# A change to a kernel

A Trainium2 kernel in raw Bass. Each change is traced through the code before it is run; then its result is given, and at the end why.

## The inputs

From the reference program:

~~~python
kernel_name = 'mk_conv_seq_d4_conv_nchw512_r2_819ffb'
~~~

The reference program's inputs, by name, type and shape:

~~~text
x: float32 [64, 256, 14, 14]
L0_conv_bn1_g: float32 [256]
L0_conv_bn1_b: float32 [256]
L0_conv_bn1_m: float32 [256]
L0_conv_bn1_v: float32 [256]
L0_conv_w_qkv_dw: float32 [256, 1, 3, 3]
L0_conv_w_qkv_pw: float32 [768, 256]
L0_conv_rel_table: float32 [169, 4]
L0_conv_w_out_dw: float32 [256, 1, 3, 3]
L0_conv_w_out_pw: float32 [256, 256]
L0_conv_bn2_g: float32 [256]
L0_conv_bn2_b: float32 [256]
L0_conv_bn2_m: float32 [256]
L0_conv_bn2_v: float32 [256]
L0_conv_w_mlp: float32 [256, 256]
L1_conv_gn_w: float32 [256]
L1_conv_gn_b: float32 [256]
L1_conv_qkv_w: float32 [768, 256]
L1_conv_qkv_b: float32 [768]
L1_conv_proj_w: float32 [256, 256]
L1_conv_proj_b: float32 [256]
L2_conv_norm_w: float32 [256]
L2_conv_norm_b: float32 [256]
L2_conv_qkv_w: float32 [768, 256]
L2_conv_qkv_b: float32 [768]
L2_conv_proj_w: float32 [256, 256]
L2_conv_proj_b: float32 [256]
L3_conv_gamma: float32 [256]
L3_conv_beta: float32 [256]
L3_conv_wq: float32 [256, 256]
L3_conv_bq: float32 [256]
L3_conv_wk: float32 [256, 256]
L3_conv_bk: float32 [256]
L3_conv_wv: float32 [256, 256]
L3_conv_bv: float32 [256]
L3_conv_wo: float32 [256, 256]
L3_conv_bo: float32 [256]
~~~

## The kernel

This version passes the check below. Parts that the changes do not touch are left out, as marked.

~~~python
import numpy as np
import concourse.bass as bass
from concourse import mybir
from contextlib import ExitStack
F32 = mybir.dt.float32
F32R = mybir.dt.float32r
I32 = mybir.dt.int32
ACT = mybir.ActivationFunctionType
ALU = mybir.AluOpType
AX = mybir.AxisListType
IMAGES, CH, SIDE = 64, 256, 14
TOK = SIDE * SIDE
HALF = TOK // 2
PAIRS = IMAGES // 2
# ... lines 15 to 20 stand in the diff
H0, D0 = 4, CH // 4
SCALE0 = D0 ** -0.5
H2, D2 = 8, CH // 8
SCALE2 = D2 ** -0.5
# ... lines 25 to 35 left out
L0_T, L0_O = (21, 22), (23, 24)
LOAD_RES = 23
# ... lines 38 to 55 stand in the diff
    "dw1": (128, KC, 9), "frac": (128, 6),
    "q0": (128, KC, CH), "k0": (128, KC, CH), "v0": (128, KC, CH), "bias0": (HALF, 8, T7),
    "dw2": (128, KC, 9), "o0": (128, KC, CH), "mlp0": (128, KC, CH),
    "gn1_w": (128, 4), "gn1_b": (128, 4), "group32": (128, 128), "group8": (128, 128),
# ... lines 60 to 68 left out
W_PARTS = {"kvb1": CH}
W_EARLY = ("k1", "q1", "v1", "vb1_rep", "p1", "q2", "k2", "v2", "vb2", "q3", "k3", "v3", "o3", "vb3", "qb3_rep")
SPLIT = {"kv1": 2 * CH, "q1": CH, "q2": CH, "k2": CH, "v2": CH, "v3": CH + 2, "q3": CH}
def build(nc, a):
    ctx = ExitStack()
    with ctx:
        def sb(name, shape, dt=F32):
            return ctx.enter_context(nc.sbuf_tensor(name, shape, dt))
        def sem(name):
            return ctx.enter_context(nc.semaphore(name))
        class Count:
            def __init__(self, name, per):
                self.sem, self.per = sem(name), per
            def at(self, p, k):
                return p * self.per + k
        class Bank:
            def __init__(self, name, tensor, uses):
                self.t = tensor
                self.before, fills, reads = {}, 0, 0
                self.first = uses[0][0]
                for use, f, r in uses:
                    self.before[use] = (fills, reads, f, r)
                    fills, reads = fills + f, reads + r
                self.filled, self.emptied = Count(name + "_filled", fills), Count(name + "_emptied", reads)
            def full(self, p, use):
                fills, _, f, _ = self.before[use]
                return self.filled.at(p, fills + f)
            def free(self, p, use):
                return self.emptied.at(p, self.before[use][1])
            def read(self, p, use):
                _, reads, _, r = self.before[use]
                return self.emptied.at(p, reads + r)
        def psum(name):
            return ctx.enter_context(nc.psum_tensor(name, [128, 512], F32))
# ... lines 103 to 106 left out
        ws = {name: sb(f"ws_{name}", [128, 2, KC, columns], F32R) for name, columns in SPLIT.items()}
# ... lines 108 to 111 left out
        qb2s = sb("qb2s", [128, KC])
        pb2 = sb("pb2", [128, KC])
        qu3 = sb("qu3", [128, KC])
        ob3 = sb("ob3", [128, KC])
        bqk3 = sb("bqk3", [HALF, 1])
        x_in = sb("x_in", [128, KC, N2])
        with ExitStack() as early:
# ... lines 119 to 127 stand in the diff
        yr = sb("yr", [128, KC, 2, 2, 64])
        q0 = sb("q0", [128, 2, N2])
        k0 = sb("k0", [128, 2, 2, 2 * T7])
        v0 = sb("v0", [128, 2, 2, 128])
        s0 = sb("s0", [HALF, 2, 8, T7])
        m0 = sb("m0", [HALF, 2, 8])
        d0 = sb("d0", [HALF, 2, 8])
# ... lines 135 to 142 stand in the diff
        xs1 = sb("xs1", [128, 2, KC, N2], F32R)
# ... lines 144 to 153 left out
        x2 = sb("x2", [128, KC, N2])
        x2b = sb("x2b", [128, KC, N2])
        xn2 = sb("xn2", [128, KC, N2])
        xs2 = sb("xs2", [128, 2, KC, N2], F32R)
# ... lines 158 to 167 stand in the diff
        x3 = sb("x3", [128, KC, N2])
        xn3 = sb("xn3", [128, KC, N2])
        xs3 = sb("xs3", [128, 2, KC, N2], F32R)
# ... lines 171 to 200 left out
        gn = {1: GroupNorm(1), 2: GroupNorm(2), 3: GroupNorm(3)}
        def uses(*names, reads=1):
            return [(name, 1, reads) for name in names]
# ... lines 204 to 220 stand in the diff
        bn_steps = sem("bn_steps")
        fold_filled = sem("fold_filled")
        early_high, early_steps = sem("early_high"), sem("early_steps")
# ... lines 224 to 234 left out
        k_exp_done = Count("k_exp_done", 4)
        k_rsum = Count("k_rsum", 4)
        k_scaled = Count("k_scaled", 4)
# ... lines 238 to 244 stand in the diff
        l3_rsum = Count("l3_rsum", 2)
# ... lines 246 to 252 stand in the diff
            with eng.Fori(LAST_LAG + 1, PAIRS - 1) as t:
# ... lines 254 to 256 left out
        def pair_of(t, u, start):
            if start % SLOTS != u:
                return None
            p = t - start // SLOTS
            return p if not isinstance(t, int) or 0 <= p < PAIRS else None
# ... lines 262 to 268 left out
        def has_before(p):
            return not isinstance(p, int) or p > 0
        def of_image(i):
            return slice(i * TOK, (i + 1) * TOK)
        def of_tile(i, tc):
            return slice(i * TOK + tc * HALF, i * TOK + (tc + 1) * HALF)
        def of_chunk(m):
            return slice(128 * m, 128 * (m + 1))
# ... lines 277 to 287 stand in the diff
            def parts(name, k, src, at=0):
                columns = slice(at, at + src.shape[-1])
                return ws[name][:, 0, k, columns], ws[name][:, 1, k, columns], src
            for k in range(KC):
                yield parts("kv1", k, w["k1"][:, k])
                for name in ("q1", "q2", "k2", "v2"):
                    yield parts(name, k, w[name][:, k])
# ... lines 295 to 301 stand in the diff
        FOLDS = 6
# ... lines 303 to 325 left out
                        sp.wait_ge(bank_b.emptied.sem, bank_b.free(p, "pw0"))
# ... lines 327 to 331 left out
                        sp.wait_ge(bank_c.emptied.sem, bank_c.read(p, "out1"))
                        alone()
                        if has_before(p):
                            sp.wait_ge(bank_n.emptied.sem, bank_n.read(p - 1, "proj1"))
# ... lines 336 to 339 left out
                        sp.wait_ge(bank_n.emptied.sem, bank_n.read(p, "proj1"))
# ... lines 341 to 353 left out
        def _(pool):
# ... lines 355 to 384 left out
            def normalized(p, n, bank, src, dst):
                t = gn[n]
                weight, bias = w[f"gn{n}_w"], w[f"gn{n}_b"]
                link = linker(pool, t.steps, p, 0)
                pool.wait_ge(bank.emptied.sem, bank.read(p, "gn"))
                pool.wait_ge(t.done.sem, t.done.at(p, 0))
                link(g.tensor_tensor(t.t[:], t.group[:, 0], t.group[:, 0], ALU.mult))
                link(g.tensor_tensor(t.v[:], t.group[:, 1], t.t[:], ALU.subtract))
                alone()
                link(g.tensor_scalar(t.v[:], t.v[:], 0.0, EPS, ALU.max, ALU.add))
                alone()
                link(g.tensor_scalar(t.half[:], t.v[:], -0.5, None, ALU.mult))
                alone()
                link(g.tensor_scalar(t.y[:].bitcast(I32), t.v[:].bitcast(I32), -0.5, MAGIC, ALU.mult, ALU.add))
                for _ in range(NEWTON):
                    link(g.tensor_tensor(t.t[:], t.y[:], t.y[:], ALU.mult))
                    link(g.tensor_tensor(t.t[:], t.t[:], t.half[:], ALU.mult))
                    alone()
                    link(g.tensor_scalar(t.t[:], t.t[:], 1.5, None, ALU.add))
                    link(g.tensor_tensor(t.y[:], t.y[:], t.t[:], ALU.mult))
                link(g.tensor_tensor(t.scale[:], t.y[:], weight[:], ALU.mult))
                link(g.tensor_tensor(t.t[:], t.group[:, 0], t.scale[:], ALU.mult))
                link(g.tensor_tensor(t.shift[:], bias[:], t.t[:], ALU.subtract))
                for c in range(KC):
                    for i in range(2):
                        j = 2 * c + i
                        alone()
                        g.tensor_scalar(dst[:, c, of_image(i)], src[:, c, of_image(i)], t.scale[:, j:j + 1],
                                        t.shift[:, j:j + 1], ALU.mult, ALU.add).then_inc(t.done.sem, 1)
            def step(t):
                for u in range(SLOTS):
# ... lines 416 to 419 left out
                            pool.wait_ge(bank_a.emptied.sem, bank_a.free(p, "q0"))
# ... lines 421 to 431 left out
                        pool.wait_ge(bank_e.emptied.sem, bank_e.read(p, "v3"))
# ... lines 433 to 438 left out
                    for i in range(2):
                        p = pair_of(t, u, L3_S[i] + 1)
                        if p is not None:
                            pool.wait_ge(l3_rsum.sem, l3_rsum.at(p, i + 1))
                            for tc in range(2):
                                j = 2 * i + tc
                                alone()
# ... lines 446 to 461 stand in the diff
                            resize(p, c)
            run(pool, step)
        @block.scalar
        def _(act):
            s = nc.scalar
            act.wait_ge(weights_in, WEIGHTS)
            for n, (high, low, src) in enumerate(early_sources()):
                if n == PLAIN:
                    act.wait_ge(fold_filled, FOLDS)
                s.copy(high, src).then_inc(early_high, 1)
# ... lines 472 to 499 stand in the diff
                            act.wait_ge(x_loaded.sem, x_loaded.at(p, 16))
                            if has_before(p):
# ... lines 502 to 525 left out
                    for i in range(2):
# ... lines 527 to 531 left out
                        if p is not None:
                            act.wait_ge(bank_a.filled.sem, bank_a.full(p, f"t{i}"))
                            s.copy(pt0[:, i].rearrange("p m n -> p (m n)"), bank_a.t[:, 0:N2]).then_inc(bank_a.emptied.sem, 1)
                        p = pair_of(t, u, L0_O[i])
                        if p is not None:
# ... lines 537 to 543 stand in the diff
                        p = pair_of(t, u, L0_PW[c])
                        if p is not None:
                            act.wait_ge(bank_b.emptied.sem, bank_b.read(p, f"pw{c}"))
                            s.activation(act0[:, c], x1[:, c], ACT.Relu, scale=bn_scale[:, 2 + c:3 + c],
                                         bias=bn_shift[:, 2 + c:3 + c]).then_inc(act0_done.sem, 1)
# ... lines 549 to 562 left out
                    for i in range(2):
                        p = pair_of(t, u, L1_CTX[i])
                        if p is not None:
                            act.wait_ge(bank_c.filled.sem, bank_c.full(p, f"ctx{i}"))
                            act.wait_ge(q_rsum.sem, q_rsum.at(p, KC))
# ... lines 568 to 602 stand in the diff
                            act.wait_ge(bank_e.filled.sem, bank_e.full(p, f"v{j}"))
                            s.copy(v3t[:, j], bank_e.t[0:HALF, 0:CH + 1]).then_inc(bank_e.emptied.sem, 1)
# ... lines 605 to 626 left out
        def _(dve):
# ... lines 628 to 648 left out
            for n, (high, low, src) in enumerate(early_sources()):
                dve.wait_ge(early_high, n + 1 if n < PLAIN else PLAIN + FOLDED)
# ... lines 651 to 660 stand in the diff
                link = linker(dve, t.stat_steps, p, 8)
                dve.wait_ge(t.steps.sem, t.steps.at(p, 0))
                for j in range(4):
                    v.bn_stats(t.stats[:, j], src[:, j // 2, of_image(j % 2)]).then_inc(t.stat_steps.sem, 1)
# ... lines 665 to 671 left out
            def group_means(p, n, bank):
                t = gn[n]
                dve.wait_ge(bank.filled.sem, bank.full(p, "gn"))
                dve.wait_ge(t.steps.sem, t.steps.at(p, 0))
# ... lines 676 to 687 stand in the diff
                            dve.wait_ge(bank_a.filled.sem, bank_a.full(p, f"s{i}"))
                            dve.wait_ge(l0_probs.sem, l0_probs.at(p, 0))
                            v.tensor_tensor(s0[:, i].rearrange("p j n -> p (j n)"), bank_a.t[0:HALF, 0:8 * T7],
# ... lines 691 to 704 left out
                    for c in range(KC):
# ... lines 706 to 713 left out
                        if p is not None:
                            dve.wait_ge(bank_b.filled.sem, bank_b.full(p, f"mlp{c}"))
                            dve.wait_ge(act0_done.sem, act0_done.at(p, KC))
                            v.tensor_tensor(x1[:, c], bank_b.t[:, 0:N2], x1[:, c], ALU.add
                                            ).then_inc(bank_b.emptied.sem, 1)
                    p = pair_of(t, u, GN1[0])
                    if p is not None:
                        dve.wait_ge(bank_b.emptied.sem, bank_b.read(p, "mlp1"))
# ... lines 722 to 728 stand in the diff
                            dve.wait_ge(bank_c.filled.sem, bank_c.full(p, f"kv{j}"))
                            v.tensor_tensor(kv[:, j], bank_c.t[0:HALF, :], kvb1[:], ALU.add).then_inc(bank_c.emptied.sem, 1)
                            dve.wait_ge(bank_c.emptied.sem, bank_c.read(p, f"kv{j}"))
# ... lines 732 to 751 left out
                    for c in range(KC):
                        p = pair_of(t, u, L1_OUT[c])
                        if p is not None:
# ... lines 755 to 757 left out
                            v.scalar_tensor_tensor(out=x2[:, c], in0=bank_c.t[:, 0:N2], scalar=w["pb1"][:, c:c + 1],
                                                   in1=xn1[:, c], op0=ALU.add, op1=ALU.add
# ... lines 760 to 766 stand in the diff
                    if p is not None:
                        dve.wait_ge(bank_n.filled.sem, bank_n.full(p, "rt"))
                        v.tensor_copy(rt2[:], bank_n.t[0:H2, 0:N2]).then_inc(bank_n.emptied.sem, 1)
                    for i in range(2):
# ... lines 771 to 777 stand in the diff
                    for c in range(KC):
                        p = pair_of(t, u, L2_PROJ[c])
                        if p is not None:
                            dve.wait_ge(bank_n.filled.sem, bank_n.full(p, f"proj{c}"))
                            dve.wait_ge(hop_done.sem, hop_done.at(p, 16))
                            dve.wait_ge(gn[3].done.sem, gn[3].done.at(p, 0))
                            dve.wait_ge(out_ready.sem, out_ready.at(p, 0))
# ... lines 785 to 791 stand in the diff
                                dve.wait_ge(gn[n].high.sem, gn[n].high.at(p, c + 1))
                                v.tensor_tensor(dst[:, 1, c], src[:, c], dst[:, 0, c], ALU.subtract).then_inc(gn[n].low.sem, 1)
                    p = pair_of(t, u, GN2[0])
                    if p is not None:
                        dve.wait_ge(bank_c.emptied.sem, bank_c.read(p, "out1"))
# ... lines 797 to 810 stand in the diff
                            both = slice(2 * i, 2 * i + 2)
                            dve.wait_ge(bank_e.filled.sem, bank_e.full(p, f"s{i}"))
# ... lines 813 to 841 left out
                                        dve.wait_ge(bank_a.emptied.sem, bank_a.read(p - 1, "q1"))
# ... lines 843 to 855 left out
                                    dve.wait_ge(bank_b.emptied.sem, bank_b.free(p, "pw0"))
# ... lines 857 to 863 left out
        def _(pe):
            def mm(dst, lhsT, rhs, start, stop):
                return nc.tensor.matmul(dst, lhsT, rhs, start=start, stop=stop)
            def product(dst, lhsT, rhs, ks=KC):
                for k in range(ks):
                    ins = mm(dst, lhsT(k), rhs(k), k == 0, k == ks - 1)
                return ins
            def split_product(dst, lhsT, rhs):
                terms = [(k, a, b) for k in range(KC) for a, b in ((0, 0), (0, 1), (1, 0))]
                for k, a, b in terms:
                    ins = mm(dst, lhsT(a, k), rhs(b, k), (k, a, b) == terms[0], (k, a, b) == terms[-1])
                return ins
            eye = w["eye"]
            pe.wait_ge(weights_in, WEIGHTS)
            for m in range(KC):
                last = product(bank_a.t[:, m * CH:(m + 1) * CH], lambda k: w["v1"][:, k, of_chunk(m)], lambda k: w["p1"][:, k])
            last.then_inc(fold_filled, 1)
            product(ps_b[0:HALF, 0:CH], lambda k: w["vb1_rep"][:, k], lambda k: w["p1"][:, k]).then_inc(fold_filled, 1)
# ... lines 882 to 936 stand in the diff
                            pe.wait_ge(bank_a.emptied.sem, bank_a.free(p, f"q{c}"))
                            pe.wait_ge(conv1_steps.sem, conv1_steps.at(p, KC * 9))
                            product(bank_a.t[:, 0:N2], lambda k: w["q0"][:, k, of_chunk(c)],
# ... lines 940 to 985 left out
                                pe.wait_ge(bank_n.emptied.sem, bank_n.free(p - 2, "rt"))
# ... lines 987 to 1003 left out
                                          lambda b, k: ws["kv1"][:, b, k]).then_inc(bank_c.filled.sem, 1)
# ... lines 1005 to 1019 left out
                    for c in range(KC):
                        p = pair_of(t, u, L1_OUT[c])
                        if p is not None:
                            pe.wait_ge(bank_c.emptied.sem, bank_c.free(p, f"out{c}"))
                            for i in range(2):
                                last = product(bank_c.t[:, of_image(i)], lambda k: cx[:, i, k, of_chunk(c)],
                                               lambda k: qe[:, k, of_image(i)])
                            last.then_inc(bank_c.filled.sem, 1)
                    for c in range(KC):
# ... lines 1029 to 1059 stand in the diff
                        pe.wait_ge(bank_n.emptied.sem, bank_n.free(p, "rt"))
                        pe.wait_ge(rden_done.sem, rden_done.at(p, 1))
                        for j in range(4):
                            last = nc.tensor.transpose(bank_n.t[0:H2, j * HALF:(j + 1) * HALF], rden2[:, j],
                                                       eye[0:HALF, 0:HALF])
                        last.then_inc(bank_n.filled.sem, 1)
                    for i in range(2):
                        p = pair_of(t, u, L2_REP[i])
                        if p is not None:
                            pe.wait_ge(bank_n.emptied.sem, bank_n.free(p, f"rep{i}"))
                            for c in range(KC):
                                last = mm(bank_n.t[:, of_image(c)], w["heads"][:, c], rt2[:, of_image(i)], True, True)
                            last.then_inc(bank_n.filled.sem, 1)
                    for c in range(KC):
                        p = pair_of(t, u, L2_PROJ[c])
                        if p is not None:
                            pe.wait_ge(bank_n.emptied.sem, bank_n.free(p, f"proj{c}"))
                            product(bank_n.t[:, 0:N2], lambda k: w["p2"][:, k, of_chunk(c)], lambda k: a2[:, :, k]
                                    ).then_inc(bank_n.filled.sem, 1)
                    for j in range(4):
                        p = pair_of(t, u, L3_V[j])
                        if p is not None:
                            pe.wait_ge(bank_e.emptied.sem, bank_e.free(p, f"v{j}"))
                            pe.wait_ge(gn[3].low.sem, gn[3].low.at(p, KC))
                            split_product(bank_e.t[0:HALF, 0:CH + 2], lambda a, k: xs3[:, a, k, of_tile(j // 2, j % 2)],
                                          lambda b, k: ws["v3"][:, b, k]).then_inc(bank_e.filled.sem, 1)
# ... lines 1086 to 1128 left out
    at = np.linspace(0.0, SIDE - 1, R7, dtype=np.float32)[:6]
# ... lines 1130 to 1140 left out
    at = (r[:, None] - kr[None] + R7 - 1) * side + (c[:, None] - kc[None] + R7 - 1)
# ... lines 1142 to 1176 left out
~~~

## The check

Each version is built for the chip and then run in the instruction-level simulator with its race detector on. The run must end, and the outputs must be finite and agree with the reference within bounds. A version can fail by a data race, a semaphore race, a deadlock, NaN or inf, wrong values, a read of memory that it has not written, or a refusal by the build. The simulator fills memory that was never written with NaN and refuses most reads of bytes that still belong to an earlier tile. The race detector takes semaphore waits and drains, with what follows from them, as order. Queue order serves between TensorE's matmuls and transposes, except in the row-tile case below; on another engine it does not order a compute instruction's write after an earlier compute instruction's read, whatever the distance. It also counts as data races, when nothing orders them, two engines on one PSUM bank and 32-partition quadrant, reads included; two matmuls from different row tiles of one tiling mode into one bank and quadrant; and two Pool instructions in which different Q7 cores both read or both write the same 16 partitions, the cores being counted from each operand's start partition. A wait on an engine's compute instruction covers its earlier compute instructions. Most reads of SBUF or PSUM bytes last written under another tensor's name are refused, padding included.

## Change 1, to the kernel above

~~~diff
--- before.py
+++ after.py
@@ -15,6 +15,7 @@
 KC = CH // 128
 N2 = 2 * TOK
 PAD = SIDE + 2
+STEP = SIDE + 1
 EPS = 1e-5
 R7 = 7
 T7 = R7 * R7
@@ -38,18 +39,20 @@
 CONV2 = (25, 26, 26, 27, 28, 29, 29, 30, 30)
 L0_PW, L0_MLP = (31, 32), (34, 35)
 GN1 = (35, 36, 36, 39)
-L1_KV, L1_Q, L1_CTX, L1_OUT = (40, 41, 42, 43), (44, 45), (46, 47), (48, 49)
-GN2 = (49, 50, 50, 52)
-HOP = 62
-L2_QK = ((53, 54), (57, 58))
-L2_V = (55, 60)
-ATT = 55
+L1_KV, L1_Q, L1_CTX, L1_OUT = (40, 41, 41, 42), (43, 43), (44, 45), (46, 47)
+GN2 = (47, 48, 48, 51)
+HOP = 60
+L2_QK = ((52, 52), (54, 54))
+L2_V = (53, 55)
+ATT = 53
 UNITS = 2 * H2
-L2_RDEN, L2_RT, L2_REP, L2_PROJ = ATT + UNITS, 71, (72, 73), (73, 74)
-GN3 = (76, 77, 77, 79)
-HOP_OUT = 77
-L3_V, L3_Q, L3_S, L3_T, L3_O = (81, 82, 83, 84), (85, 86), (87, 88), (89, 90), (91, 92)
-STORE = 91
+HG = 4
+GROUPS = UNITS // HG
+L2_RDEN, L2_RT, L2_REP, L2_PROJ = 67, 69, (70, 71), (72, 73)
+GN3 = (73, 74, 74, 77)
+HOP_OUT = 75
+L3_V, L3_Q, L3_S, L3_T, L3_O = (78, 79, 80, 81), (82, 83), (84, 85), (86, 87), (88, 89)
+STORE = 89
 LAST_LAG = STORE // SLOTS
 W_SHAPES = {
     "bn_g": (128, 4), "bn_b": (128, 4), "bn_m": (128, 4), "bn_v": (128, 4),
@@ -119,9 +122,9 @@
             for name in W_EARLY:
                 w[name] = early.enter_context(nc.sbuf_tensor("w_" + name, list(W_SHAPES[name]), F32))
         x_res = sb("x_res", [128, KC, N2])
-        xpad = sb("xpad", [128, KC, 2 * PAD, PAD])
-        CR = 2 * PAD - 2
-        y1 = sb("y1", [128, KC, 2 * PAD, SIDE])
+        xpad = sb("xpad", [128, KC, 2 * STEP + 1, PAD])
+        CR = 2 * STEP - 1
+        y1 = sb("y1", [128, KC, 2 * STEP, SIDE])
         rs_d = sb("rs_d", [128, 2 * SIDE, 6])
         rs_x = sb("rs_x", [128, 2 * SIDE, R7])
         rs_e = sb("rs_e", [128, 2, 6, R7])
@@ -135,8 +138,8 @@
         r0 = sb("r0", [HALF, 2, 8])
         p0 = sb("p0", [HALF, 8, 2, 64])
         pt0 = sb("pt0", [128, 2, 2, TOK])
-        opad = sb("opad", [128, 2, 2 * PAD, PAD])
-        y2 = sb("y2", [128, KC, 2 * PAD, SIDE])
+        opad = sb("opad", [128, 2, 2 * STEP + 1, PAD])
+        y2 = sb("y2", [128, KC, 2 * STEP, SIDE])
         act0 = sb("act0", [128, KC, N2])
         x1 = sb("x1", [128, KC, N2])
         xn1 = sb("xn1", [128, KC, N2])
@@ -158,10 +161,10 @@
         q2 = sb("q2", [128, KC, N2])
         k2 = sb("k2", [128, KC, N2])
         v2 = sb("v2", [HALF, 2, 2, CH])
-        nm2 = sb("nm2", [HALF, 2, 2])
-        e2 = sb("e2", [HALF, 2, 2, TOK])
+        nm2 = sb("nm2", [HALF, HG, 2])
+        e2 = sb("e2", [HALF, HG, 2, TOK])
         den2 = sb("den2", [HALF, 4, H2])
-        pt2 = sb("pt2", [HALF, 2, 2, TOK])
+        pt2 = sb("pt2", [HALF, HG, 2, TOK])
         a2 = sb("a2", [128, 2, KC, TOK])
         rden2 = sb("rden2", [HALF, 4, H2])
         rt2 = sb("rt2", [H2, 2 * TOK])
@@ -204,17 +207,18 @@
         ps_b = psum("ps_b")
         bank_a = Bank("l0_attention", psum("ps_a"), [
             *uses("q0", "q1"), *uses("k", "v", reads=2), *uses("s0", "s1", "t0", "t1"), *uses("o0", "o1", reads=2)])
-        bank_b = Bank("l0_tail", ps_b, uses("pw0", "pw1", "mlp0", "mlp1"))
-        bank_n = Bank("l2_tail", ps_b, uses("rt", "rep0", "rep1", "proj0", "proj1"))
-        bank_c = Bank("l1_main", psum("ps_c"), [
-            *uses("gn", "kv0", "kv1", "kv2", "kv3"), *uses("q0", "q1", "ctx0", "ctx1", reads=2), *uses("out0", "out1")])
-        bank_d = Bank("l2_head", psum("ps_d"), uses("gn", "q0", "k0", "v0", "q1", "k1", "v1"))
+        bank_b = Bank("l0_tail", ps_b, uses("pw0", "pw1", "mlp0", "mlp1", "gn"))
+        bank_n = Bank("l2_tail", ps_b, uses("rt", "rep0", "rep1", "proj0", "proj1", "gn"))
+        bank_c = Bank("l1_and_l2_head", psum("ps_c"), [
+            *uses("kv0", "kv1", "kv2", "kv3"), *uses("q0", "q1", "ctx0", "ctx1", reads=2), *uses("out0", "out1"),
+            *uses("gn", "hq0", "hk0", "hv0", "hq1", "hk1", "hv1")])
         bank_e = Bank("l3_main", psum("ps_e"), [
-            *uses("gn", "v0", "v1", "v2", "v3", "q0", "q1"), *uses("s0", "s1", reads=2), *uses("t0", "t1"),
+            *uses("v0", "v1", "v2", "v3", "q0", "q1"), *uses("s0", "s1", reads=2), *uses("t0", "t1"),
             *uses("o0", "o1", reads=2)])
-        bank_s = Bank("l2_scores", psum("ps_s"), uses(*range(UNITS), reads=2))
-        bank_t = Bank("l2_turned", psum("ps_t"), uses(*range(UNITS)))
-        bank_o = Bank("l2_heads_out", psum("ps_o"), [(0, H2, 1), (1, H2, 1)])
+        ps_s = ctx.enter_context(nc.psum_tensor("ps_s", [128, HG, 512], F32))
+        bank_s = [Bank(f"l2_head{j}", ps_s[:, j], [
+            use for g in range(GROUPS) for use in (
+                (("s", g), 1, 2), (("t", g), 1, 1), *([(("o", g), 1, 1)] if j == 0 else []))]) for j in range(HG)]
         weights_in = sem("weights_in")
         consts_set = sem("consts_set")
         sp_held, pool_held, dve_held = sem("sp_held"), sem("pool_held"), sem("dve_held")
@@ -238,7 +242,7 @@
         q_less_steps = Count("q_less_steps", KC * 2)
         q_rsum = Count("q_rsum", KC)
         hop_done, out_ready = Count("hop_done", 16), Count("out_ready", 16)
-        max2_done = Count("max2_done", UNITS)
+        max2_done = Count("max2_done", UNITS // 2)
         rden_done = Count("rden_done", 1)
         l3_less_steps = Count("l3_less_steps", 2 * 3)
         r_ready = Count("r_ready", 2)
@@ -246,7 +250,7 @@
         p3_done = Count("p3_done", 4)
         stored = Count("stored", 16)
         block = ctx.enter_context(nc.Block())
-        splits = ((1, GN1, bank_c, xn1, xs1), (2, GN2, bank_d, xn2, xs2), (3, GN3, bank_e, xn3, xs3))
+        splits = ((1, GN1, bank_c, "q1", xn1, xs1), (2, GN2, bank_c, "hv1", xn2, xs2), (3, GN3, bank_e, "q1", xn3, xs3))
         def run(eng, step):
             for t in range(-1, LAST_LAG + 1):
                 step(t)
@@ -277,11 +281,11 @@
         def conv_images(tile, c):
             return tile[:, c].rearrange("p (i r) n -> p i r n", i=2)[:, :, 0:SIDE, :]
         def inside(tile, c):
-            return tile[:, c].rearrange("p (i r) n -> p i r n", i=2)[:, :, 1:SIDE + 1, 1:SIDE + 1]
+            return tile[:, c, 0:2 * STEP].rearrange("p (i r) n -> p i r n", i=2)[:, :, 1:SIDE + 1, 1:SIDE + 1]
         def window(tile, c, k):
             return tile[:, c, k // 3:k // 3 + CR, k % 3:k % 3 + SIDE]
         def turned(n):
-            return pt2[:, n % 2].rearrange("p c n -> p (c n)")
+            return pt2[:, n % HG].rearrange("p c n -> p (c n)")
         def of_fold(k):
             return slice(k * CH, (k + 1) * CH)
         def early_sources():
@@ -295,7 +299,7 @@
             for k in range(KC):
                 yield parts("kv1", k, bank_a.t[:, of_fold(k)], CH)
                 yield parts("q3", k, bank_c.t[:, of_fold(k)])
-                yield parts("v3", k, (bank_d, bank_e)[k].t[:, 0:CH + 2])
+                yield parts("v3", k, (bank_s[1], bank_e)[k].t[:, 0:CH + 2])
         WEIGHTS = 16 * len(W_SHAPES)
         CONSTS = 6
         BN_STEPS = 3 + 3 * NEWTON + 3 + 1
@@ -446,16 +450,18 @@
                                 g.tensor_scalar(e3[:, j], e3[:, j], r3[:, j:j + 1], None, ALU.mult).then_inc(p3_done.sem, 1)
                     p = pair_of(t, u, GN1[2])
                     if p is not None:
-                        pool.wait_ge(bank_c.emptied.sem, bank_c.free(p, "gn"))
-                        normalized(p, 1, bank_c, x1, xn1)
+                        if has_before(p):
+                            pool.wait_ge(bank_c.emptied.sem, bank_c.read(p - 1, "out1"))
+                        normalized(p, 1, bank_b, x1, xn1)
                     p = pair_of(t, u, GN2[2])
                     if p is not None:
                         pool.wait_ge(gn[2].low.sem, gn[2].low.at(p, 0))
-                        normalized(p, 2, bank_d, x2, xn2)
+                        normalized(p, 2, bank_c, x2, xn2)
                     p = pair_of(t, u, GN3[2])
                     if p is not None:
-                        pool.wait_ge(bank_e.emptied.sem, bank_e.free(p, "gn"))
-                        normalized(p, 3, bank_e, x3, xn3)
+                        if has_before(p):
+                            pool.wait_ge(bank_e.filled.sem, bank_e.full(p - 1, "s1"))
+                        normalized(p, 3, bank_n, x3, xn3)
                     for c in range(KC):
                         p = pair_of(t, u, RESIZE[c])
                         if p is not None:
@@ -472,28 +478,40 @@
             act.wait_ge(early_steps, EARLY_STEPS)
             act.wait_ge(bn_steps, BN_STEPS)
             act.wait_ge(consts_set, CONSTS)
+            def exp2(p, g, j):
+                i, h = g // 2, HG * (g % 2) + j
+                act.wait_ge(max2_done.sem, max2_done.at(p, 2 * g + j // 2 + 1))
+                for tc in range(2):
+                    s.activation(e2[:, j, tc], bank_s[j].t[0:HALF, of_image(tc)], ACT.Exp, bias=nm2[:, j, tc:tc + 1],
+                                 accum_out=den2[:, 2 * i + tc, h:h + 1]).then_inc(bank_s[j].emptied.sem, 1)
+            def turned2(p, g, j):
+                act.wait_ge(bank_s[j].filled.sem, bank_s[j].full(p, ("t", g)))
+                s.copy(turned(j), bank_s[j].t[0:HALF, 0:N2]).then_inc(bank_s[j].emptied.sem, 1)
             def step(t):
                 for u in range(SLOTS):
-                    for n in range(UNITS):
-                        p = pair_of(t, u, ATT + n + 1)
-                        if p is not None:
-                            act.wait_ge(bank_t.filled.sem, bank_t.full(p, n))
-                            if n > 1 or has_before(p):
-                                act.wait_ge(bank_o.filled.sem, bank_o.filled.at(p, n - 1))
-                            s.copy(turned(n), bank_t.t[0:HALF, 0:N2]).then_inc(bank_t.emptied.sem, 1)
-                    for n in range(UNITS):
-                        p = pair_of(t, u, ATT + n)
-                        if p is not None:
-                            i, h = n // H2, n % H2
-                            act.wait_ge(max2_done.sem, max2_done.at(p, n + 1))
-                            if n or has_before(p):
-                                act.wait_ge(bank_t.filled.sem, bank_t.filled.at(p, n - 1))
-                            if h == 0:
+                    for g in range(GROUPS):
+                        start = ATT + HG * g
+                        p = pair_of(t, u, start)
+                        if p is not None:
+                            if g % 2 == 0:
                                 act.wait_ge(rden_done.sem, rden_done.at(p, 0))
-                            for tc in range(2):
-                                s.activation(e2[:, n % 2, tc], bank_s.t[0:HALF, of_image(tc)], ACT.Exp,
-                                             bias=nm2[:, n % 2, tc:tc + 1], accum_out=den2[:, 2 * i + tc, h:h + 1]
-                                             ).then_inc(bank_s.emptied.sem, 1)
+                            exp2(p, g, 0)
+                            exp2(p, g, 1)
+                        p = pair_of(t, u, start + 1)
+                        if p is not None:
+                            exp2(p, g, 2)
+                            turned2(p, g, 0)
+                            exp2(p, g, 3)
+                            turned2(p, g, 1)
+                        p = pair_of(t, u, start + 2)
+                        if p is not None:
+                            turned2(p, g, 2)
+                            turned2(p, g, 3)
+                        p = pair_of(t, u, start + 3)
+                        if p is not None:
+                            act.wait_ge(bank_s[0].filled.sem, bank_s[0].full(p, ("o", g)))
+                            act.wait_ge(bank_n.emptied.sem, bank_n.free(p, "rt"))
+                            s.copy(a2[:, g // 2, g % 2], bank_s[0].t[:, 0:TOK]).then_inc(bank_s[0].emptied.sem, 1)
                     for c in range(KC):
                         p = pair_of(t, u, BN1[c])
                         if p is not None:
@@ -537,7 +555,7 @@
                             act.wait_ge(bank_a.filled.sem, bank_a.full(p, f"o{i}"))
                             act.wait_ge(conv2_steps.sem, conv2_steps.at(p, 0))
                             for m in range(2):
-                                s.copy(opad[:, m, i * PAD + 1:i * PAD + 1 + SIDE, 1:SIDE + 1],
+                                s.copy(opad[:, m, i * STEP + 1:i * STEP + 1 + SIDE, 1:SIDE + 1],
                                        bank_a.t[:, of_image(m)].rearrange("p (r n) -> p r n", r=SIDE)
                                        ).then_inc(bank_a.emptied.sem, 1)
                     for c in range(KC):
@@ -568,35 +586,30 @@
                             for c in range(KC):
                                 s.activation(cx[:, i, c], bank_c.t[:, c * CH:(c + 1) * CH], ACT.Copy,
                                              scale=rq[:, c, i:i + 1]).then_inc(bank_c.emptied.sem, 1)
-                    for n, stage, bank, src, dst in splits:
+                    for n, stage, bank, ends, src, dst in splits:
                         p = pair_of(t, u, stage[3])
                         if p is not None:
-                            act.wait_ge(bank.emptied.sem, bank.free(p, bank.first))
+                            if has_before(p):
+                                act.wait_ge(bank.filled.sem, bank.full(p - 1, ends))
                             for c in range(KC):
                                 act.wait_ge(gn[n].done.sem, gn[n].done.at(p, 2 * (c + 1)))
                                 s.copy(dst[:, 0, c], src[:, c]).then_inc(gn[n].high.sem, 1)
                     for c in range(KC):
                         p = pair_of(t, u, L2_QK[c][0])
                         if p is not None:
-                            act.wait_ge(bank_d.filled.sem, bank_d.full(p, f"q{c}"))
-                            s.activation(q2[:, c], bank_d.t[:, 0:N2], ACT.Identity, bias=qb2s[:, c:c + 1], scale=SCALE2
-                                         ).then_inc(bank_d.emptied.sem, 1)
+                            act.wait_ge(bank_c.filled.sem, bank_c.full(p, f"hq{c}"))
+                            s.activation(q2[:, c], bank_c.t[:, 0:N2], ACT.Identity, bias=qb2s[:, c:c + 1], scale=SCALE2
+                                         ).then_inc(bank_c.emptied.sem, 1)
                         p = pair_of(t, u, L2_QK[c][1])
                         if p is not None:
-                            act.wait_ge(bank_d.filled.sem, bank_d.full(p, f"k{c}"))
-                            s.activation(k2[:, c], bank_d.t[:, 0:N2], ACT.Identity, bias=w["kb2"][:, c:c + 1]
-                                         ).then_inc(bank_d.emptied.sem, 1)
+                            act.wait_ge(bank_c.filled.sem, bank_c.full(p, f"hk{c}"))
+                            s.activation(k2[:, c], bank_c.t[:, 0:N2], ACT.Identity, bias=w["kb2"][:, c:c + 1]
+                                         ).then_inc(bank_c.emptied.sem, 1)
                     for i in range(2):
                         p = pair_of(t, u, L2_V[i])
                         if p is not None:
-                            act.wait_ge(bank_d.filled.sem, bank_d.full(p, f"v{i}"))
-                            s.copy(v2[:, i].rearrange("p c n -> p (c n)"), bank_d.t[0:HALF, :]).then_inc(bank_d.emptied.sem, 1)
-                    for i in range(2):
-                        p = pair_of(t, u, ATT + H2 * (i + 1) + 1)
-                        if p is not None:
-                            act.wait_ge(bank_o.filled.sem, bank_o.full(p, i))
-                            act.wait_ge(bank_n.emptied.sem, bank_n.free(p, "rt"))
-                            s.copy(a2[:, i].rearrange("p c n -> p (c n)"), bank_o.t[:, 0:N2]).then_inc(bank_o.emptied.sem, 1)
+                            act.wait_ge(bank_c.filled.sem, bank_c.full(p, f"hv{i}"))
+                            s.copy(v2[:, i].rearrange("p c n -> p (c n)"), bank_c.t[0:HALF, :]).then_inc(bank_c.emptied.sem, 1)
                     for j in range(4):
                         p = pair_of(t, u, L3_V[j])
                         if p is not None:
@@ -651,10 +664,10 @@
                 v.tensor_tensor(low, src, high, ALU.subtract).then_inc(early_steps, 1)
             dve.wait_ge(fold_filled, FOLDS)
             v.tensor_copy(kvb1[:, CH:2 * CH], ps_b[0:HALF, 0:CH]).then_inc(early_steps, 1)
-            v.tensor_tensor(pb2[:], bank_s.t[:, 0:KC], w["pb2"][:], ALU.add).then_inc(early_steps, 1)
-            v.tensor_copy(qu3[:], bank_s.t[:, 2:2 + KC]).then_inc(early_steps, 1)
-            v.tensor_tensor(ob3[:], bank_s.t[:, 4:4 + KC], w["ob3"][:], ALU.add).then_inc(early_steps, 1)
-            v.tensor_copy(bqk3[:], bank_s.t[0:HALF, 6:7]).then_inc(early_steps, 1)
+            v.tensor_tensor(pb2[:], bank_s[0].t[:, 0:KC], w["pb2"][:], ALU.add).then_inc(early_steps, 1)
+            v.tensor_copy(qu3[:], bank_s[0].t[:, 2:2 + KC]).then_inc(early_steps, 1)
+            v.tensor_tensor(ob3[:], bank_s[0].t[:, 4:4 + KC], w["ob3"][:], ALU.add).then_inc(early_steps, 1)
+            v.tensor_copy(bqk3[:], bank_s[0].t[0:HALF, 6:7]).then_inc(early_steps, 1)
             dve.wait_ge(early_steps, EARLY_STEPS)
             def group_stats(p, n, src):
                 t = gn[n]
@@ -676,12 +689,16 @@
                 v.tensor_copy(t.group[:], bank.t[:, 0:8].rearrange("p (a b) -> p a b", a=2)).then_inc(bank.emptied.sem, 1)
             def step(t):
                 for u in range(SLOTS):
-                    for n in range(UNITS):
-                        p = pair_of(t, u, ATT + n)
-                        if p is not None:
-                            dve.wait_ge(bank_s.filled.sem, bank_s.full(p, n))
-                            v.tensor_reduce(out=nm2[:, n % 2], in_=bank_s.t[0:HALF, 0:N2].rearrange("p (c n) -> p c n", c=2),
-                                            axis=AX.X, op=ALU.max, negate=True).then_inc(max2_done.sem, 1)
+                    for g in range(GROUPS):
+                        p = pair_of(t, u, ATT + HG * g)
+                        if p is not None:
+                            for m in range(2):
+                                two = slice(2 * m, 2 * m + 2)
+                                for bank in bank_s[two]:
+                                    dve.wait_ge(bank.filled.sem, bank.full(p, ("s", g)))
+                                v.tensor_reduce(out=nm2[:, two],
+                                                in_=ps_s[0:HALF, two, 0:N2].rearrange("p b (c n) -> p b c n", c=2),
+                                                axis=AX.X, op=ALU.max, negate=True).then_inc(max2_done.sem, 1)
                     for i in range(2):
                         p = pair_of(t, u, L0_S[i])
                         if p is not None:
@@ -722,7 +739,7 @@
                         group_stats(p, 1, x1)
                     p = pair_of(t, u, GN1[1])
                     if p is not None:
-                        group_means(p, 1, bank_c)
+                        group_means(p, 1, bank_b)
                     for j in range(4):
                         p = pair_of(t, u, L1_KV[j])
                         if p is not None:
@@ -760,7 +777,8 @@
                                                    ).then_inc(bank_c.emptied.sem, 1)
                     p = pair_of(t, u, L2_RDEN)
                     if p is not None:
-                        dve.wait_ge(bank_s.emptied.sem, bank_s.read(p, UNITS - 1))
+                        for bank in bank_s:
+                            dve.wait_ge(bank.emptied.sem, bank.read(p, ("s", GROUPS - 1)))
                         dve.wait_ge(bank_n.filled.sem, bank_n.filled.at(p, 0))
                         v.reciprocal(rden2[:], den2[:]).then_inc(rden_done.sem, 1)
                     p = pair_of(t, u, L2_RT)
@@ -771,7 +789,7 @@
                         p = pair_of(t, u, L2_REP[i])
                         if p is not None:
                             dve.wait_ge(bank_n.filled.sem, bank_n.full(p, f"rep{i}"))
-                            dve.wait_ge(bank_o.emptied.sem, bank_o.emptied.at(p, i + 1))
+                            dve.wait_ge(bank_s[0].emptied.sem, bank_s[0].read(p, ("o", 2 * i + 1)))
                             v.tensor_tensor(a2[:, i].rearrange("p c n -> p (c n)"), bank_n.t[:, 0:N2],
                                             a2[:, i].rearrange("p c n -> p (c n)"), ALU.mult
                                             ).then_inc(bank_n.emptied.sem, 1)
@@ -785,7 +803,7 @@
                             v.scalar_tensor_tensor(out=x3[:, c], in0=bank_n.t[:, 0:N2], scalar=pb2[:, c:c + 1],
                                                    in1=x2b[:, c], op0=ALU.add, op1=ALU.add
                                                    ).then_inc(bank_n.emptied.sem, 1)
-                    for n, stage, _, src, dst in splits:
+                    for n, stage, _, _, src, dst in splits:
                         p = pair_of(t, u, stage[3])
                         if p is not None:
                             for c in range(KC):
@@ -797,14 +815,14 @@
                         group_stats(p, 2, x2)
                     p = pair_of(t, u, GN2[1])
                     if p is not None:
-                        group_means(p, 2, bank_d)
+                        group_means(p, 2, bank_c)
                     p = pair_of(t, u, GN3[0])
                     if p is not None:
                         dve.wait_ge(bank_n.emptied.sem, bank_n.read(p, "proj1"))
                         group_stats(p, 3, x3)
                     p = pair_of(t, u, GN3[1])
                     if p is not None:
-                        group_means(p, 3, bank_e)
+                        group_means(p, 3, bank_n)
                     for i in range(2):
                         p = pair_of(t, u, L3_S[i])
                         if p is not None:
@@ -882,55 +900,64 @@
             for m in range(KC):
                 last = product(bank_c.t[:, m * CH:(m + 1) * CH], lambda k: w["q3"][:, k, of_chunk(m)], lambda k: w["k3"][:, k])
             last.then_inc(fold_filled, 1)
-            for m, t in enumerate((bank_d.t, bank_e.t)):
+            for m, t in enumerate((bank_s[1].t, bank_e.t)):
                 product(t[:, 0:CH], lambda k: w["v3"][:, k, of_chunk(m)], lambda k: w["o3"][:, k])
                 product(t[:, CH:CH + 2], lambda k: w["q3"][:, k, of_chunk(m)],
                         lambda k: w["kb3"][:, k:k + 1].broadcast_to([128, 2])).then_inc(fold_filled, 1)
             for m in range(KC):
-                product(bank_s.t[:, m:m + 1], lambda k: w["p2"][:, k, of_chunk(m)], lambda k: w["vb2"][:, k:k + 1])
-                product(bank_s.t[:, 2 + m:3 + m], lambda k: w["k3"][:, k, of_chunk(m)], lambda k: w["qb3"][:, k:k + 1])
-                product(bank_s.t[:, 4 + m:5 + m], lambda k: w["o3"][:, k, of_chunk(m)], lambda k: w["vb3"][:, k:k + 1])
-            product(bank_s.t[0:HALF, 6:7], lambda k: w["qb3_rep"][:, k], lambda k: w["kb3"][:, k:k + 1]).then_inc(fold_filled, 1)
+                product(bank_s[0].t[:, m:m + 1], lambda k: w["p2"][:, k, of_chunk(m)], lambda k: w["vb2"][:, k:k + 1])
+                product(bank_s[0].t[:, 2 + m:3 + m], lambda k: w["k3"][:, k, of_chunk(m)], lambda k: w["qb3"][:, k:k + 1])
+                product(bank_s[0].t[:, 4 + m:5 + m], lambda k: w["o3"][:, k, of_chunk(m)], lambda k: w["vb3"][:, k:k + 1])
+            product(bank_s[0].t[0:HALF, 6:7], lambda k: w["qb3_rep"][:, k], lambda k: w["kb3"][:, k:k + 1]).then_inc(fold_filled, 1)
             pe.wait_ge(early_steps, EARLY_STEPS)
             pe.wait_ge(consts_set, CONSTS)
-            def scores2(p, n):
-                i, c, r = n // H2, (n % H2) // 4, 32 * (n % 4)
-                pe.wait_ge(bank_s.emptied.sem, bank_s.free(p, n))
-                if n == 0:
-                    pe.wait_ge(bank_d.emptied.sem, bank_d.read(p, "k0"))
-                if n == 4:
-                    pe.wait_ge(bank_d.emptied.sem, bank_d.read(p, "k1"))
+            def scores2(p, g):
+                i, c = g // 2, g % 2
+                for bank in bank_s:
+                    pe.wait_ge(bank.emptied.sem, bank.free(p, ("s", g)))
+                if g < 2:
+                    pe.wait_ge(bank_c.emptied.sem, bank_c.read(p, f"hk{c}"))
                 for tc in range(2):
-                    last = mm(bank_s.t[0:HALF, of_image(tc)], q2[r:r + 32, c, of_tile(i, tc)],
-                              k2[r:r + 32, c, of_image(i)], True, True)
-                last.then_inc(bank_s.filled.sem, 1)
-            def turn2(p, n):
-                pe.wait_ge(bank_t.emptied.sem, bank_t.free(p, n))
-                pe.wait_ge(bank_s.emptied.sem, bank_s.read(p, n))
+                    for j, bank in enumerate(bank_s):
+                        head = slice(32 * j, 32 * j + 32)
+                        ins = mm(bank.t[0:HALF, of_image(tc)], q2[head, c, of_tile(i, tc)], k2[head, c, of_image(i)],
+                                 True, True)
+                        if tc == 1:
+                            ins.then_inc(bank.filled.sem, 1)
+            def turn2(p, g, j):
+                bank = bank_s[j]
+                pe.wait_ge(bank.emptied.sem, bank.read(p, ("s", g)))
                 for tc in range(2):
                     for sc in range(2):
-                        last = nc.tensor.transpose(bank_t.t[0:HALF, of_tile(sc, tc)],
-                                                   e2[:, n % 2, tc, sc * HALF:(sc + 1) * HALF], eye[0:HALF, 0:HALF])
-                last.then_inc(bank_t.filled.sem, 1)
-            def values2(p, n):
-                i, h = n // H2, n % H2
-                c, r = h // 4, 32 * (h % 4)
-                if h == 0:
-                    pe.wait_ge(bank_o.emptied.sem, bank_o.free(p, i))
-                    pe.wait_ge(bank_d.emptied.sem, bank_d.read(p, f"v{i}"))
-                pe.wait_ge(bank_t.emptied.sem, bank_t.read(p, n))
-                product(bank_o.t[r:r + 32, of_image(c)], lambda sc: v2[:, i, sc, 32 * h:32 * h + 32],
-                        lambda sc: pt2[:, n % 2, sc]).then_inc(bank_o.filled.sem, 1)
+                        last = nc.tensor.transpose(bank.t[0:HALF, of_tile(sc, tc)],
+                                                   e2[:, j, tc, sc * HALF:(sc + 1) * HALF], eye[0:HALF, 0:HALF])
+                last.then_inc(bank.filled.sem, 1)
+            def values2(p, g):
+                i, c = g // 2, g % 2
+                if c == 0:
+                    pe.wait_ge(bank_c.emptied.sem, bank_c.read(p, f"hv{i}"))
+                for bank in bank_s:
+                    pe.wait_ge(bank.emptied.sem, bank.read(p, ("t", g)))
+                for sc in range(2):
+                    for j in range(HG):
+                        h = HG * c + j
+                        last = mm(bank_s[0].t[32 * j:32 * j + 32, 0:TOK], v2[:, i, sc, 32 * h:32 * h + 32], pt2[:, j, sc],
+                                  sc == 0, sc == 1)
+                last.then_inc(bank_s[0].filled.sem, 1)
             def step(t):
                 for u in range(SLOTS):
-                    for n in range(UNITS):
-                        p = pair_of(t, u, ATT + n + 1)
-                        if p is not None:
-                            turn2(p, n)
-                    for n in range(UNITS):
-                        p = pair_of(t, u, ATT + n)
-                        if p is not None:
-                            scores2(p, n)
+                    for g in range(GROUPS):
+                        start = ATT + HG * g
+                        for j in range(HG):
+                            p = pair_of(t, u, start + 1 + j // 2)
+                            if p is not None:
+                                turn2(p, g, j)
+                        p = pair_of(t, u, start + 3)
+                        if p is not None:
+                            values2(p, g)
+                        p = pair_of(t, u, start)
+                        if p is not None:
+                            scores2(p, g)
                     for c in range(KC):
                         p = pair_of(t, u, L0_Q[c])
                         if p is not None:
@@ -1029,31 +1056,27 @@
                         for name, start in zip(("q", "k"), L2_QK[c]):
                             p = pair_of(t, u, start)
                             if p is not None:
-                                pe.wait_ge(bank_d.emptied.sem, bank_d.free(p, f"{name}{c}"))
+                                pe.wait_ge(bank_c.emptied.sem, bank_c.free(p, f"h{name}{c}"))
                                 pe.wait_ge(gn[2].low.sem, gn[2].low.at(p, KC))
-                                split_product(bank_d.t[:, 0:N2], lambda a, k: ws[f"{name}2"][:, a, k, of_chunk(c)],
-                                              lambda b, k: xs2[:, b, k]).then_inc(bank_d.filled.sem, 1)
+                                split_product(bank_c.t[:, 0:N2], lambda a, k: ws[f"{name}2"][:, a, k, of_chunk(c)],
+                                              lambda b, k: xs2[:, b, k]).then_inc(bank_c.filled.sem, 1)
                     for i in range(2):
                         p = pair_of(t, u, L2_V[i])
                         if p is not None:
-                            pe.wait_ge(bank_d.emptied.sem, bank_d.free(p, f"v{i}"))
+                            pe.wait_ge(bank_c.emptied.sem, bank_c.free(p, f"hv{i}"))
                             for tc in range(2):
-                                last = split_product(bank_d.t[0:HALF, tc * CH:(tc + 1) * CH],
+                                last = split_product(bank_c.t[0:HALF, tc * CH:(tc + 1) * CH],
                                                      lambda a, k: xs2[:, a, k, of_tile(i, tc)],
                                                      lambda b, k: ws["v2"][:, b, k])
-                            last.then_inc(bank_d.filled.sem, 1)
-                    for n, stage, bank, group in ((1, GN1, bank_c, "group32"), (2, GN2, bank_d, "group8"),
-                                                  (3, GN3, bank_e, "group8")):
+                            last.then_inc(bank_c.filled.sem, 1)
+                    for n, stage, bank, group in ((1, GN1, bank_b, "group32"), (2, GN2, bank_c, "group8"),
+                                                  (3, GN3, bank_n, "group8")):
                         p = pair_of(t, u, stage[1])
                         if p is not None:
                             pe.wait_ge(bank.emptied.sem, bank.free(p, "gn"))
                             pe.wait_ge(gn[n].stats_ready.sem, gn[n].stats_ready.at(p, 1))
                             mm(bank.t[:, 0:8], w[group][:], gn[n].mine[:].rearrange("p a b -> p (a b)"), True, True
                                ).then_inc(bank.filled.sem, 1)
-                    for n in range(UNITS):
-                        p = pair_of(t, u, ATT + n + 2)
-                        if p is not None:
-                            values2(p, n)
                     p = pair_of(t, u, L2_RT)
                     if p is not None:
                         pe.wait_ge(bank_b.emptied.sem, bank_b.free(min(p + 3, PAIRS) if isinstance(p, int) else p + 3, "pw0"))
~~~

### Trace

1. The diff, in order.
 - STEP=15 is added.
 - Stage numbers move: L1_*, GN2, HOP, L2_*, ATT=53, GN3, HOP_OUT, L3_*, STORE=89. HG=4 and GROUPS=4 are new.
 - xpad and opad get 31 rows, y1 and y2 get 30, CR=29. nm2, e2 and pt2 grow from 2 to 4 entries.
 - Banks: bank_d, bank_t and bank_o go. bank_b and bank_n each gain a last use "gn". bank_c holds layer 1 and the layer 2 head. bank_e loses "gn". ps_s is [128,4,512] with four Bank objects, and bank 0 also holds "o".
 - max2_done per pair is 8. `splits` gains a name, `ends`.
 - `inside` is cut to 2*STEP rows; `turned` is taken modulo HG; one v3 fold source moves.
 - Pool: the waits before `normalized` change.
 - ACT: `exp2`, `turned2` and the a2 copy are regrouped; the opad offset uses STEP; the split waits change; the head reads move to bank_c.
 - DVE: the fold reads, the paired max, the group_means banks, the RDEN waits and the rep waits change.
 - PE: scores2, turn2, values2, their order in `step`, the head products and the gn banks change.

2. Padding. `2 * STEP + 1` = 31 rows: image 0 in rows 1 to 14, shared pad row 15, image 1 in rows 16 to 29, pad row 30. `window` reaches row 2+29=31 exclusive, which is in bounds. `inside` splits 30 rows into 2×15 and takes rows 1 to 14 of each. `i * STEP + 1` gives 1 and 16, which agrees. Closed.

3. PSUM count: a, b, c, e are four banks and ps_s has 4×2 KiB, eight in all, as many as before. SBUF growth: e2 and pt2 add 3136 B each and nm2 adds 16 B; xpad and opad save 128 B each, y1 and y2 save 224 B each. The net is about 5.6 KB; the total cannot be formed from the printed lines.

4. Row tiles. Do the four K=32 matmuls of scores2 collide? Head j sits on partitions 32j and writes `bank.t` of bank j, so each row tile has its own bank. The Trainium skill's PSUM page makes writes from different row tiles of one tiling mode into one bank × quadrant the error; there is none here. In values2 all four j write bank 0 with K=98, in quadrants 32j. `sc == 0` starts each quadrant, and first_mm clears only the quadrants it writes, so the sc/j interleave keeps the sums. Closed.

5. DVE's paired max waits for the "s" fill of banks 2m and 2m+1, and ACT's `exp2` waits for `2 * g + j // 2 + 1`; for g=0, j=0..3 that gives 1,1,2,2. The reduction reads ps_s through its parent tensor, the same name. Is nm2 overwritten too early? scores2 of the next group waits for the "s", "t" and "o" reads, which follow the exps. Ordered.

6. Normalization buffers. xn1 is guarded by `bank_c.read(p - 1, "out1")`, whose DVE read is the last user of xn1. xs1 waits for the "q1" fill of p-1, after its kv and q products. xs2 waits for "hv1", its last product. xn2 keeps the gn[2].low wait. xn3 waits for the "s1" fill; the readers in L3_S are in lines left out. No fault appears in the printed lines.

7. SLOTS is left out, so its value is bounded from the lines. A stage `start` of pair p runs at slot S·p+start on each engine.
 - At L2_RT (69) PE waits for `bank_b.free(p+3, "pw0")`, which needs the "gn" of pair p+2 at 36. PE itself issues that, so 36+2S ≤ 68 and S ≤ 16.
 - PE's group loop runs scores2(p,0) at 53, before the g=3 branch that does values2(p-1,3) at 68-S. scores2 waits for that "o" to be read, so 68-S < 53 and S ≥ 16.
 - So S is 16, or the pipeline stops already at one of these two waits.

8. bank_c with S=16: kv at 40..42, q 43, ctx 44,45, out 46,47, gn 48, hq0/hk0 52, hv0 53, hq1/hk1 54, hv1 55, next pair's kv0 at 56. The order equals the Bank list on PE. Closed.

9. bank_b and bank_n: p+2's gn lies at 68 in p's frame, before rt at 69. pw0 of p+3 lies at 79, after p's gn at 74. Closed.

10. The a2 copy. ACT at start+3 runs `act.wait_ge(bank_n.emptied.sem, bank_n.free(p, "rt"))` before `s.copy(a2[:, g // 2, g % 2], ...)`. It used to run at ATT+9=64; for g=0 it is now at 56. Question: are all bank_n reads of p-1 done without ACT going further? bank_n has six uses of one read each, so for p=1 the value is 6: rt, rep0, rep1, proj0, proj1 and gn of pair 0.

11. Slots by hand. Pair 0: rt 69, rep 70 and 71, proj0 72, proj1 73, gn 74. Pair 1, g=0: scores2 at 16+53=69, turns at 70 and 71, values2 and ACT's copy at 72. Pair 1, g=1: scores2 at 16+57=73. At slot 72 ACT waits for emptied ≥ 6. Through slot 72 PE has filled rt, rep0, rep1 and proj0, so DVE can bring emptied to 4 at most.

12. Can PE reach proj1 at slot 73? In its `step` the group loop stands first: at u=9, `scores2(1, 1)` runs `pe.wait_ge(bank.emptied.sem, bank.free(p, ("s", g)))`. Bank 0's reads per group are 2+1+1=4, so the value is 16+4=20, and the twentieth is ACT's read of ("o", 0) in pair 1. That is the copy still held at bank_n. proj1 of pair 0 (start 73, u=9) comes later in the same slot's code, and gn one slot later. ACT waits for PE's proj1 and gn; PE waits for ACT's copy. DVE cannot add emptied counts without PE's fills.

13. Is there a way round? The waits stand in each engine's instruction stream, and no other instruction increments bank_s[0].emptied for that use or bank_n.filled. Pair 0 escapes because `free(0, "rt")` is 0. Pair 1 meets it every time, whatever the timing. Another S does not help: gn of p-1 would have to lie at or before 56, so S ≥ 18, against S ≤ 16 in step 7.

14. Weighing. The addressing, bank and row-tile suspicions closed; the SBUF total and the L3_S readers stay unseen and are only possible faults. The cycle of steps 10 to 12 is certain on every schedule, in pair 1 at its first value group. The forecast is a deadlock.

Verdict before the run: it deadlocks (chance of passing: 4 in 100).

### Result

The version deadlocked.

~~~text
DeadlockException: Deadlock detected!
simulate(): machine quiescent with 6 timeline(s) still parked — deadlock:
  Core 0: DVE waits for PE, PE waits for ACT, ACT waits for DVE.
  The program has branches, so an instruction said to be still to come may never run.
  Core 0: DVE is stuck at I-5182 (EventSemaphore, just before kernel.py:699): l2_head0_filled (Sem128) is 15 and must be >= 16. PE I-8181 (Matmult, kernel.py:884) would add 1, but comes 6 instructions after I-8175, where PE is stuck; 80 more instructions would add to it.
  Core 0: PE is stuck at I-8175 (EventSemaphore, just before kernel.py:884): l2_head0_emptied (Sem129) is 19 and must be >= 20. ACT I-2929 (TensorCopy, kernel.py:514) would add 1, but ACT is stuck at it; 108 more instructions would add to it.
  Core 0: ACT is stuck at I-2929 (TensorCopy, kernel.py:514): l2_tail_emptied (Sem123) is 4 and must be >= 6. DVE I-5202 (TensorScalarPtr, kernel.py:803) would add 1, but comes 12 instructions after I-5182, where DVE is stuck; 43 more instructions would add to it.
  Core 0: SP is stuck at I-135 (EventSemaphore, just before kernel.py:348): l2_tail_emptied (Sem123) is 4 and must be >= 5. DVE I-5202 (TensorScalarPtr, kernel.py:803) would add 1, but comes 12 instructions after I-5182, where DVE is stuck; 43 more instructions would add to it.
  Core 0: PL is stuck at I-847 (EventSemaphore, just before kernel.py:433): k_rsum (Sem157) is 8 and must be >= 9. DVE I-5189 (Reciprocal, kernel.py:755) would add 1, but comes 5 instructions after I-5182, where DVE is stuck; 23 more instructions would add to it.
~~~

## Trying a fix

Steps 10 to 13 found it: ACT's `s.copy(a2...)` is held at l2_tail_emptied 4 of 6, PE at l2_head0_emptied 19 of 20, DVE at l2_head0_filled 15 of 16. Waiting only for proj1's reads, with both projections before slot 72, keeps a2 protected and breaks the cycle.

~~~diff
--- before.py
+++ after.py
@@ -49,5 +49,5 @@
 HG = 4
 GROUPS = UNITS // HG
-L2_RDEN, L2_RT, L2_REP, L2_PROJ = 67, 69, (70, 71), (72, 73)
+L2_RDEN, L2_RT, L2_REP, L2_PROJ = 67, 69, (69, 70), (70, 71)
 GN3 = (73, 74, 74, 77)
 HOP_OUT = 75
@@ -511,5 +511,6 @@
                         if p is not None:
                             act.wait_ge(bank_s[0].filled.sem, bank_s[0].full(p, ("o", g)))
-                            act.wait_ge(bank_n.emptied.sem, bank_n.free(p, "rt"))
+                            if has_before(p):
+                                act.wait_ge(bank_n.filled.sem, bank_n.full(p - 1, "proj1"))
                             s.copy(a2[:, g // 2, g % 2], bank_s[0].t[:, 0:TOK]).then_inc(bank_s[0].emptied.sem, 1)
                     for c in range(KC):
~~~

With S=16, proj1 of pair p-1 is issued at slot 71, before the copy's slot 72, and its fill follows both a2 multiplies and both projection reads. The last "o" is read at 68, before rep1 at 70. New same-slot handoffs are rt to rep0 and rep1 to proj0; printed PE and DVE order permits them. No memory is added. Left-out L3_S readers of xn3 and a fault hidden by the early stop remain risks, but a pass is likelier. Chance of passing: 76 in 100.

The patched version passed the check.

The pass confirms that the cycle is gone (the patched version was not run on a chip) and that no later fault was hidden, the left-out `L3_S` readers included as far as this check reaches. The patch cures the fault: the copy still waits for a2's last readers. It gives up the change's separate slots for rt and rep0 and for rep1 and proj0. By the code both hunks are needed, but neither was tested alone. The printed lines show no other fault.

## Why change 1 failed

The deciding rule comes from the code: a wait cannot pass when its increments stand behind instructions that wait on it. Before the change the first a2 copy ran at `ATT + H2 + 1` = 64, slot 80 in the previous pair's frame, while proj1 stood at 74, so the whole-round wait was already satisfiable.

A chip would hang too (not run): the same semaphore waits stand in its instruction streams, and the Trainium skill's page on debugging hangs names unsatisfiable waits as a cause.

The trace in hindsight. The forecast was right, and steps 10 to 12 decided it. Step 7 inferred 16 slots from printed waits because the value is left out; both bounds recompute, and step 13 covers other values. The result settles step 3's open space total, since the build went through. Step 6's doubt about xn3 rests on left-out `L3_S` lines; the failing run stopped in slot 73, before pair 0's layer 3 at 78, and left it open. The patched version keeps that wait and passed.

To carry over. When a copy guarded by a wait on a whole bank's previous round is moved earlier in a software pipeline, place that round's last use in the same slot frame and check that no engine must pass the copy's own increment before issuing it.
